# First full kernel for the DLRM tower: embedding gather, banded pairwise dot products on TensorE, and a three-layer MLP, hand-synchronised over five engines

A Trainium2 kernel in raw Bass, reviewed for correctness before it was run.

## The reference

~~~python
import numpy as np
import jax
import jax.numpy as jnp
def _softmax(x, axis=-1):
    return jax.nn.softmax(x, axis=axis)
def _gelu(x):
    return jax.nn.gelu(x, approximate=True)
def _silu(x):
    return jax.nn.silu(x)
def _sigmoid(x):
    return jax.nn.sigmoid(x)
def _layernorm(x, axis=-1, eps=1e-05):
    m = jnp.mean(x, axis=axis, keepdims=True)
    v = jnp.var(x, axis=axis, keepdims=True)
    return (x - m) / jnp.sqrt(v + eps)
def _scatter_add(tgt, idx, src, axis=0):
    return tgt.at[idx].add(src)
def _segment_sum(src, seg, n):
    return jax.ops.segment_sum(src, seg, n)
kernel_name = 'mk_dlrm_tower_d1_rec_r8_cfe735'
def setup_inputs(seed: int=0):
    np.random.seed(seed)
    _w = jnp.asarray
    def _rec_inputs():
        import jax
        import jax.numpy as jnp
        _tk = jax.random.key(seed)
        dense_ctx = jax.random.normal(jax.random.fold_in(_tk, 190), (512, 16), jnp.float32)
        ids = jnp.stack([jax.random.randint(jax.random.fold_in(_tk, 200 + f), (512,), 0, v, jnp.int32) for f, v in enumerate([1250, 125000, 12500, 12500, 12500, 125000, 125000, 12500, 1000, 1250, 1250, 125000, 1250, 1000, 1000, 12500, 125000, 1250, 12500, 125000, 1000, 125000, 1250, 1250, 125000, 1250, 12500, 125000, 125000, 1250, 125000, 12500, 125000, 125000, 1250, 125000, 1000, 1000, 12500, 12500, 12500, 12500, 1000, 1250, 1000, 1250, 1000, 1250, 1000, 12500])], axis=1)
        tbl_0 = 0.05 * jax.random.normal(jax.random.fold_in(_tk, 500 + 0), (1250, 16), jnp.float32)
        tbl_1 = 0.05 * jax.random.normal(jax.random.fold_in(_tk, 500 + 1), (125000, 16), jnp.float32)
        tbl_2 = 0.05 * jax.random.normal(jax.random.fold_in(_tk, 500 + 2), (12500, 16), jnp.float32)
        tbl_3 = 0.05 * jax.random.normal(jax.random.fold_in(_tk, 500 + 3), (12500, 16), jnp.float32)
        tbl_4 = 0.05 * jax.random.normal(jax.random.fold_in(_tk, 500 + 4), (12500, 16), jnp.float32)
        tbl_5 = 0.05 * jax.random.normal(jax.random.fold_in(_tk, 500 + 5), (125000, 16), jnp.float32)
        tbl_6 = 0.05 * jax.random.normal(jax.random.fold_in(_tk, 500 + 6), (125000, 16), jnp.float32)
        tbl_7 = 0.05 * jax.random.normal(jax.random.fold_in(_tk, 500 + 7), (12500, 16), jnp.float32)
        tbl_8 = 0.05 * jax.random.normal(jax.random.fold_in(_tk, 500 + 8), (1000, 16), jnp.float32)
        tbl_9 = 0.05 * jax.random.normal(jax.random.fold_in(_tk, 500 + 9), (1250, 16), jnp.float32)
        tbl_10 = 0.05 * jax.random.normal(jax.random.fold_in(_tk, 500 + 10), (1250, 16), jnp.float32)
        tbl_11 = 0.05 * jax.random.normal(jax.random.fold_in(_tk, 500 + 11), (125000, 16), jnp.float32)
        tbl_12 = 0.05 * jax.random.normal(jax.random.fold_in(_tk, 500 + 12), (1250, 16), jnp.float32)
        tbl_13 = 0.05 * jax.random.normal(jax.random.fold_in(_tk, 500 + 13), (1000, 16), jnp.float32)
        tbl_14 = 0.05 * jax.random.normal(jax.random.fold_in(_tk, 500 + 14), (1000, 16), jnp.float32)
        tbl_15 = 0.05 * jax.random.normal(jax.random.fold_in(_tk, 500 + 15), (12500, 16), jnp.float32)
        tbl_16 = 0.05 * jax.random.normal(jax.random.fold_in(_tk, 500 + 16), (125000, 16), jnp.float32)
        tbl_17 = 0.05 * jax.random.normal(jax.random.fold_in(_tk, 500 + 17), (1250, 16), jnp.float32)
        tbl_18 = 0.05 * jax.random.normal(jax.random.fold_in(_tk, 500 + 18), (12500, 16), jnp.float32)
        tbl_19 = 0.05 * jax.random.normal(jax.random.fold_in(_tk, 500 + 19), (125000, 16), jnp.float32)
        tbl_20 = 0.05 * jax.random.normal(jax.random.fold_in(_tk, 500 + 20), (1000, 16), jnp.float32)
        tbl_21 = 0.05 * jax.random.normal(jax.random.fold_in(_tk, 500 + 21), (125000, 16), jnp.float32)
        tbl_22 = 0.05 * jax.random.normal(jax.random.fold_in(_tk, 500 + 22), (1250, 16), jnp.float32)
        tbl_23 = 0.05 * jax.random.normal(jax.random.fold_in(_tk, 500 + 23), (1250, 16), jnp.float32)
        tbl_24 = 0.05 * jax.random.normal(jax.random.fold_in(_tk, 500 + 24), (125000, 16), jnp.float32)
        tbl_25 = 0.05 * jax.random.normal(jax.random.fold_in(_tk, 500 + 25), (1250, 16), jnp.float32)
        tbl_26 = 0.05 * jax.random.normal(jax.random.fold_in(_tk, 500 + 26), (12500, 16), jnp.float32)
        tbl_27 = 0.05 * jax.random.normal(jax.random.fold_in(_tk, 500 + 27), (125000, 16), jnp.float32)
        tbl_28 = 0.05 * jax.random.normal(jax.random.fold_in(_tk, 500 + 28), (125000, 16), jnp.float32)
        tbl_29 = 0.05 * jax.random.normal(jax.random.fold_in(_tk, 500 + 29), (1250, 16), jnp.float32)
        tbl_30 = 0.05 * jax.random.normal(jax.random.fold_in(_tk, 500 + 30), (125000, 16), jnp.float32)
        tbl_31 = 0.05 * jax.random.normal(jax.random.fold_in(_tk, 500 + 31), (12500, 16), jnp.float32)
        tbl_32 = 0.05 * jax.random.normal(jax.random.fold_in(_tk, 500 + 32), (125000, 16), jnp.float32)
        tbl_33 = 0.05 * jax.random.normal(jax.random.fold_in(_tk, 500 + 33), (125000, 16), jnp.float32)
        tbl_34 = 0.05 * jax.random.normal(jax.random.fold_in(_tk, 500 + 34), (1250, 16), jnp.float32)
        tbl_35 = 0.05 * jax.random.normal(jax.random.fold_in(_tk, 500 + 35), (125000, 16), jnp.float32)
        tbl_36 = 0.05 * jax.random.normal(jax.random.fold_in(_tk, 500 + 36), (1000, 16), jnp.float32)
        tbl_37 = 0.05 * jax.random.normal(jax.random.fold_in(_tk, 500 + 37), (1000, 16), jnp.float32)
        tbl_38 = 0.05 * jax.random.normal(jax.random.fold_in(_tk, 500 + 38), (12500, 16), jnp.float32)
        tbl_39 = 0.05 * jax.random.normal(jax.random.fold_in(_tk, 500 + 39), (12500, 16), jnp.float32)
        tbl_40 = 0.05 * jax.random.normal(jax.random.fold_in(_tk, 500 + 40), (12500, 16), jnp.float32)
        tbl_41 = 0.05 * jax.random.normal(jax.random.fold_in(_tk, 500 + 41), (12500, 16), jnp.float32)
        tbl_42 = 0.05 * jax.random.normal(jax.random.fold_in(_tk, 500 + 42), (1000, 16), jnp.float32)
        tbl_43 = 0.05 * jax.random.normal(jax.random.fold_in(_tk, 500 + 43), (1250, 16), jnp.float32)
        tbl_44 = 0.05 * jax.random.normal(jax.random.fold_in(_tk, 500 + 44), (1000, 16), jnp.float32)
        tbl_45 = 0.05 * jax.random.normal(jax.random.fold_in(_tk, 500 + 45), (1250, 16), jnp.float32)
        tbl_46 = 0.05 * jax.random.normal(jax.random.fold_in(_tk, 500 + 46), (1000, 16), jnp.float32)
        tbl_47 = 0.05 * jax.random.normal(jax.random.fold_in(_tk, 500 + 47), (1250, 16), jnp.float32)
        tbl_48 = 0.05 * jax.random.normal(jax.random.fold_in(_tk, 500 + 48), (1000, 16), jnp.float32)
        tbl_49 = 0.05 * jax.random.normal(jax.random.fold_in(_tk, 500 + 49), (12500, 16), jnp.float32)
        _rk = jax.random.fold_in(_tk, 7)
        W_top1 = 0.0283866 * jax.random.normal(jax.random.fold_in(_tk, 801), (1241, 512), jnp.float32)
        W_top2 = 0.0441942 * jax.random.normal(jax.random.fold_in(_tk, 802), (512, 256), jnp.float32)
        W_top3 = 0.0625 * jax.random.normal(jax.random.fold_in(_tk, 803), (256, 1), jnp.float32)
        b_top1 = jnp.zeros((512,), jnp.float32)
        b_top2 = jnp.zeros((256,), jnp.float32)
        return (dense_ctx, ids, tbl_0, tbl_1, tbl_2, tbl_3, tbl_4, tbl_5, tbl_6, tbl_7, tbl_8, tbl_9, tbl_10, tbl_11, tbl_12, tbl_13, tbl_14, tbl_15, tbl_16, tbl_17, tbl_18, tbl_19, tbl_20, tbl_21, tbl_22, tbl_23, tbl_24, tbl_25, tbl_26, tbl_27, tbl_28, tbl_29, tbl_30, tbl_31, tbl_32, tbl_33, tbl_34, tbl_35, tbl_36, tbl_37, tbl_38, tbl_39, tbl_40, tbl_41, tbl_42, tbl_43, tbl_44, tbl_45, tbl_46, tbl_47, tbl_48, tbl_49, W_top1, b_top1, W_top2, b_top2, W_top3)
    dense_ctx, ids, tbl_0, tbl_1, tbl_2, tbl_3, tbl_4, tbl_5, tbl_6, tbl_7, tbl_8, tbl_9, tbl_10, tbl_11, tbl_12, tbl_13, tbl_14, tbl_15, tbl_16, tbl_17, tbl_18, tbl_19, tbl_20, tbl_21, tbl_22, tbl_23, tbl_24, tbl_25, tbl_26, tbl_27, tbl_28, tbl_29, tbl_30, tbl_31, tbl_32, tbl_33, tbl_34, tbl_35, tbl_36, tbl_37, tbl_38, tbl_39, tbl_40, tbl_41, tbl_42, tbl_43, tbl_44, tbl_45, tbl_46, tbl_47, tbl_48, tbl_49, W_top1, b_top1, W_top2, b_top2, W_top3 = _rec_inputs()
    def _L0_rec_setup():
        import jax, jax.numpy as jnp
        import numpy as np
        _NUM_FIELDS = 50
        _I_IDX, _J_IDX = np.triu_indices(_NUM_FIELDS, k=1)
        key = jax.random.key(seed)
        x = jax.random.normal(key, (2048, _NUM_FIELDS, 16), dtype=jnp.float32)
        return {'x': x}
    _L0_rec_all = _L0_rec_setup()
    _L0_rec_in = {k: v for k, v in _L0_rec_all.items() if k in ()}
    del _L0_rec_all
    return {'dense_ctx': dense_ctx, 'ids': ids, 'tbl_0': tbl_0, 'tbl_1': tbl_1, 'tbl_2': tbl_2, 'tbl_3': tbl_3, 'tbl_4': tbl_4, 'tbl_5': tbl_5, 'tbl_6': tbl_6, 'tbl_7': tbl_7, 'tbl_8': tbl_8, 'tbl_9': tbl_9, 'tbl_10': tbl_10, 'tbl_11': tbl_11, 'tbl_12': tbl_12, 'tbl_13': tbl_13, 'tbl_14': tbl_14, 'tbl_15': tbl_15, 'tbl_16': tbl_16, 'tbl_17': tbl_17, 'tbl_18': tbl_18, 'tbl_19': tbl_19, 'tbl_20': tbl_20, 'tbl_21': tbl_21, 'tbl_22': tbl_22, 'tbl_23': tbl_23, 'tbl_24': tbl_24, 'tbl_25': tbl_25, 'tbl_26': tbl_26, 'tbl_27': tbl_27, 'tbl_28': tbl_28, 'tbl_29': tbl_29, 'tbl_30': tbl_30, 'tbl_31': tbl_31, 'tbl_32': tbl_32, 'tbl_33': tbl_33, 'tbl_34': tbl_34, 'tbl_35': tbl_35, 'tbl_36': tbl_36, 'tbl_37': tbl_37, 'tbl_38': tbl_38, 'tbl_39': tbl_39, 'tbl_40': tbl_40, 'tbl_41': tbl_41, 'tbl_42': tbl_42, 'tbl_43': tbl_43, 'tbl_44': tbl_44, 'tbl_45': tbl_45, 'tbl_46': tbl_46, 'tbl_47': tbl_47, 'tbl_48': tbl_48, 'tbl_49': tbl_49, 'W_top1': W_top1, 'b_top1': b_top1, 'W_top2': W_top2, 'b_top2': b_top2, 'W_top3': W_top3}
def reference(dense_ctx, ids, tbl_0, tbl_1, tbl_2, tbl_3, tbl_4, tbl_5, tbl_6, tbl_7, tbl_8, tbl_9, tbl_10, tbl_11, tbl_12, tbl_13, tbl_14, tbl_15, tbl_16, tbl_17, tbl_18, tbl_19, tbl_20, tbl_21, tbl_22, tbl_23, tbl_24, tbl_25, tbl_26, tbl_27, tbl_28, tbl_29, tbl_30, tbl_31, tbl_32, tbl_33, tbl_34, tbl_35, tbl_36, tbl_37, tbl_38, tbl_39, tbl_40, tbl_41, tbl_42, tbl_43, tbl_44, tbl_45, tbl_46, tbl_47, tbl_48, tbl_49, W_top1, b_top1, W_top2, b_top2, W_top3):
    import jax
    import jax.numpy as jnp
    def _L0_rec_ref(x):
        import jax, jax.numpy as jnp
        import numpy as np
        _NUM_FIELDS = 50
        _I_IDX, _J_IDX = np.triu_indices(_NUM_FIELDS, k=1)
        gram = jnp.einsum('bid,bjd->bij', x, x)
        return gram[:, _I_IDX, _J_IDX]
    e = jnp.stack([tbl_0[ids[:, 0]], tbl_1[ids[:, 1]], tbl_2[ids[:, 2]], tbl_3[ids[:, 3]], tbl_4[ids[:, 4]], tbl_5[ids[:, 5]], tbl_6[ids[:, 6]], tbl_7[ids[:, 7]], tbl_8[ids[:, 8]], tbl_9[ids[:, 9]], tbl_10[ids[:, 10]], tbl_11[ids[:, 11]], tbl_12[ids[:, 12]], tbl_13[ids[:, 13]], tbl_14[ids[:, 14]], tbl_15[ids[:, 15]], tbl_16[ids[:, 16]], tbl_17[ids[:, 17]], tbl_18[ids[:, 18]], tbl_19[ids[:, 19]], tbl_20[ids[:, 20]], tbl_21[ids[:, 21]], tbl_22[ids[:, 22]], tbl_23[ids[:, 23]], tbl_24[ids[:, 24]], tbl_25[ids[:, 25]], tbl_26[ids[:, 26]], tbl_27[ids[:, 27]], tbl_28[ids[:, 28]], tbl_29[ids[:, 29]], tbl_30[ids[:, 30]], tbl_31[ids[:, 31]], tbl_32[ids[:, 32]], tbl_33[ids[:, 33]], tbl_34[ids[:, 34]], tbl_35[ids[:, 35]], tbl_36[ids[:, 36]], tbl_37[ids[:, 37]], tbl_38[ids[:, 38]], tbl_39[ids[:, 39]], tbl_40[ids[:, 40]], tbl_41[ids[:, 41]], tbl_42[ids[:, 42]], tbl_43[ids[:, 43]], tbl_44[ids[:, 44]], tbl_45[ids[:, 45]], tbl_46[ids[:, 46]], tbl_47[ids[:, 47]], tbl_48[ids[:, 48]], tbl_49[ids[:, 49]]], axis=1)
    z = _L0_rec_ref(e)
    z = z.reshape(z.shape[0], -1)
    h = jnp.concatenate([z, dense_ctx], axis=1)
    h = jnp.maximum(h @ W_top1 + b_top1, 0.0)
    h = jnp.maximum(h @ W_top2 + b_top2, 0.0)
    y = h @ W_top3
    return y
_drawn_inputs = setup_inputs
def setup_inputs(seed=0):
    import zlib
    import numpy as np
    out = dict(_drawn_inputs(seed))
    spreads = {'b_top1': (0.0, 0.1), 'b_top2': (0.0, 0.1)}
    factors = {'tbl_0': 5.194,
     'tbl_1': 5.133,
     'tbl_2': 4.317,
     'tbl_3': 4.329,
     'tbl_4': 4.764,
     'tbl_5': 4.834,
     'tbl_6': 4.26,
     'tbl_7': 4.505,
     'tbl_8': 4.934,
     'tbl_9': 4.732,
     'tbl_10': 4.399,
     'tbl_11': 4.782,
     'tbl_12': 4.333,
     'tbl_13': 4.519,
     'tbl_14': 4.888,
     'tbl_15': 4.597,
     'tbl_16': 4.927,
     'tbl_17': 4.387,
     'tbl_18': 4.62,
     'tbl_19': 4.872,
     'tbl_20': 4.442,
     'tbl_21': 4.658,
     'tbl_22': 4.802,
     'tbl_23': 4.651,
     'tbl_24': 4.275,
     'tbl_25': 4.503,
     'tbl_26': 4.425,
     'tbl_27': 4.958,
     'tbl_28': 4.51,
     'tbl_29': 5.003,
     'tbl_30': 5.211,
     'tbl_31': 5.676,
     'tbl_32': 4.678,
     'tbl_33': 4.458,
     'tbl_34': 5.459,
     'tbl_35': 4.473,
     'tbl_36': 4.781,
     'tbl_37': 4.456,
     'tbl_38': 4.57,
     'tbl_39': 4.355,
     'tbl_40': 4.688,
     'tbl_41': 4.655,
     'tbl_42': 4.658,
     'tbl_43': 4.423,
     'tbl_44': 4.31,
     'tbl_45': 4.79,
     'tbl_46': 4.552,
     'tbl_47': 4.17,
     'tbl_48': 4.658,
     'tbl_49': 4.716}
    for name, (base, spread) in spreads.items():
        noise = np.random.default_rng([zlib.crc32(name.encode()), seed]).standard_normal(out[name].shape)
        drawn = base * np.exp(spread * noise) if base else spread * noise
        out[name] = jnp.asarray(drawn.astype(out[name].dtype))
    for name, factor in factors.items():
        out[name] = (out[name] * factor).astype(out[name].dtype)
    return out
~~~

## The kernel

A first version; none has passed the check yet.

The kernel gathers 50 embedding rows per sample, transposes them so that eight samples share the 128 contraction rows, and forms the pairwise dot products by multiplying against a block-diagonal copy. Four bands cover every pair once, so the products land directly in a `[128, 13, 512]` feature tile that also holds the dense context and a row of ones for the first bias. W_top1 is permuted on the host to match, with zero rows where a product is redundant. The MLP for one 128-sample chunk is interleaved with the gram steps of the next.

~~~python
import numpy as np
import concourse.bass as bass
from concourse import mybir
from contextlib import ExitStack
P = 128
FIELDS, DIM, BATCH = 50, 16, 512
GROUPS = P // DIM
LOCALS = BATCH // GROUPS
STEP = 4
STEPS = LOCALS // STEP
SLOTS = 32
CLASSES = 2
CHUNK = 128
CHUNKS = BATCH // CHUNK
SPC = STEPS // CHUNKS
H1, H2 = 512, 256
K1 = 13
SETS = {"A": (0, 13), "B": (13, 26), "C": (26, 39), "D": (39, 50)}
LEFT = list(range(0, 50)) + list(range(0, 13))
RIGHT = list(range(13, 50)) + list(range(26, 50))
RCOL = 64
BANDS = {"A": (0, LEFT[0:39]), "D": (39, LEFT[39:63]), "B": (64, RIGHT[0:37]), "C": (101, RIGHT[37:61])}
def field_order(sizes):
    return sorted(range(len(sizes)), key=lambda f: (-sizes[f], f))
def w1_rows(order):
    pair = {}
    n = 0
    for i in range(FIELDS):
        for j in range(i + 1, FIELDS):
            pair[(i, j)] = n
            n += 1
    rows = -np.ones((P, K1), np.int64)
    for name, (lo, hi) in SETS.items():
        first, members = BANDS[name]
        for c in range(hi - lo):
            for r, m in enumerate(members):
                a, b = order[m], order[lo + c]
                key = (min(a, b), max(a, b))
                if key in pair:
                    rows[first + r, c] = pair.pop(key)
    assert not pair
    for k in range(DIM + 1):
        rows[125 + k % 3, k // 3] = n + k
    return rows
def build(nc, table, idx, offs, ident_in, rest_in, corner_in, w1_in, w2_in, b2_in, w3_in, out):
    fp32, i32 = mybir.dt.float32, mybir.dt.int32
    ALU, ACT = mybir.AluOpType, mybir.ActivationFunctionType
    with ExitStack() as ctx:
        def sb(name, shape, dt=fp32):
            return ctx.enter_context(nc.sbuf_tensor(name, shape, dt))
        def ps(name, shape):
            return ctx.enter_context(nc.psum_tensor(name, shape, fp32))
        def sem(name):
            return ctx.enter_context(nc.semaphore(name))
        NG = CLASSES * STEPS * GROUPS
        ids = sb("ids", [P, NG], i32)
        off = sb("off", [P, NG], i32)
        rows = sb("rows", [P, NG], i32)
        emb = sb("emb", [P, STEPS, CLASSES, GROUPS * DIM])
        ident = sb("ident", [P, P])
        xt = sb("xt", [P, STEPS, STEP, 128])
        NB = 4
        bd = sb("bd", [P, NB, GROUPS, STEP, FIELDS])
        z = sb("z", [P, K1, BATCH])
        w1 = sb("w1", [P, K1, H1])
        w2 = sb("w2", [P, H1 // P, H2])
        b2 = sb("b2", [P, H2])
        w3 = sb("w3", [P, H2])
        h1 = sb("h1", [P, H1])
        h1t = sb("h1t", [P, H1 // P, CHUNK])
        h2 = sb("h2", [P, H2])
        h2w = sb("h2w", [P, H2])
        y = sb("y", [P, CHUNKS])
        tr = ps("tr", [P, 2, CLASSES, P])
        gram = ps("gram", [P, 2, STEP, 256])
        h1p = ps("h1p", [P, H1])
        h1tp = ps("h1tp", [P, H1 // P, CHUNK])
        h2p = [tr]
        s_idx = sem("s_idx"); s_rows = sem("s_rows"); s_id = sem("s_id")
        s_rest = sem("s_rest"); s_w1 = sem("s_w1"); s_w2 = sem("s_w2")
        s_gat = [sem(f"s_gat{k}") for k in range(STEPS)]
        s_zero = sem("s_zero"); s_tr = sem("s_tr"); s_xt = sem("s_xt")
        s_bd = [sem(f"s_bd{k}") for k in range(NB)]
        s_gram = sem("s_gram"); s_zd = sem("s_zd"); s_zc = sem("s_zc"); s_zab = sem("s_zab")
        s_h1 = sem("s_h1"); s_relu = sem("s_relu"); s_h1t = sem("s_h1t"); s_h1c = sem("s_h1c")
        s_h2 = sem("s_h2"); s_ch = sem("s_ch"); s_y = sem("s_y"); s_out = sem("s_out")
        h2ps = ps("h2ps", [P, H2])
        block = ctx.enter_context(nc.Block())
        def gram_at(first, n, k, width, lo, cols):
            v = gram[first:first + n, k % 2, :, 0:GROUPS * width]
            return v.rearrange("p b (o j) -> p b o j", j=width)[:, :, :, lo:lo + cols]
        def z_at(first, n, k, cols):
            v = z[first:first + n, 0:cols, k * STEP * GROUPS:(k + 1) * STEP * GROUPS]
            return v.rearrange("p c (b o) -> p b o c", o=GROUPS)
        @block.gpsimd
        def _(pool):
            pool.wait_ge(s_rows, 1)
            for k in range(STEPS):
                for c in range(CLASSES):
                    for o in range(GROUPS):
                        n = (k * CLASSES + c) * GROUPS + o
                        pool.indirect_dma_start(
                            out=emb[:, k, c, o * DIM:(o + 1) * DIM], out_offset=None, in_=table[:, :],
                            in_offset=bass.IndirectOffsetOnAxis(ap=rows[:, n:n + 1], axis=0)).then_inc(s_gat[k], 16)
        def store(sp, c):
            if c < 0:
                return
            sp.wait_ge(s_y, c + 1)
            sp.dma_start(out[c * CHUNK:(c + 1) * CHUNK, :], y[:, c:c + 1]).then_inc(s_out, 16)
        @block.sync
        def _(sp):
            sp.dma_start(ids[:, :], idx).then_inc(s_idx, 16)
            sp.dma_start(off[:, :], offs).then_inc(s_idx, 16)
            sp.dma_start(ident[:, :], ident_in).then_inc(s_id, 16)
            sp.dma_start(z[125:128, :, :], rest_in[0:3]).then_inc(s_rest, 16)
            sp.dma_start(z[63:64, :, :], rest_in[3:4]).then_inc(s_rest, 16)
            sp.dma_start(z[39:63, 11:13, :], corner_in).then_inc(s_rest, 16)
            sp.dma_start(w1[:, :, :], w1_in).then_inc(s_w1, 16)
            sp.dma_start(w2[:, :, :], w2_in).then_inc(s_w2, 16)
            sp.dma_start(b2[:, :], b2_in.partition_broadcast(P)).then_inc(s_w2, 16)
            sp.dma_start(w3[:, :], w3_in.partition_broadcast(P)).then_inc(s_w2, 16)
            for k in range(STEPS):
                if k < NB:
                    sp.wait_ge(s_zero, k + 1)
                else:
                    sp.wait_ge(s_gram, k - NB + 1)
                sp.wait_ge(s_xt, k + 1)
                for o in range(GROUPS):
                    g = slice(o * DIM, (o + 1) * DIM)
                    sp.dma_start(bd[g, k % NB, o, :, :], xt[g, k, :, 13:63]).then_inc(s_bd[k % NB], 16)
                if k % SPC == 0 and k:
                    store(sp, k // SPC - 2)
            store(sp, CHUNKS - 2)
            store(sp, CHUNKS - 1)
            sp.wait_ge(s_out, 16 * CHUNKS)
        @block.tensor
        def _(pe):
            def top1(c, ks):
                if c == 0 and ks[0] == 0:
                    pe.wait_ge(s_w1, 16)
                    pe.wait_ge(s_rest, 48)
                if ks[0] == 0:
                    pe.wait_ge(s_zab, SPC * (c + 1))
                    if c:
                        pe.wait_ge(s_relu, c)
                for k in ks:
                    mm = nc.tensor.matmul(h1p[:, :], z[:, k, c * CHUNK:(c + 1) * CHUNK], w1[:, k, :],
                                          start=k == 0, stop=k == K1 - 1)
                if ks[-1] == K1 - 1:
                    mm.then_inc(s_h1, 1)
            def turn(c):
                pe.wait_ge(s_relu, c + 1)
                if c:
                    pe.wait_ge(s_h1c, c)
                for m in range(H1 // P):
                    mm = nc.tensor.transpose(h1tp[:, m, :], h1[:, m * P:(m + 1) * P], ident[:, :])
                mm.then_inc(s_h1t, 1)
            def top2(c):
                if c == 0:
                    pe.wait_ge(s_w2, 48)
                pe.wait_ge(s_h1c, c + 1)
                if c:
                    pe.wait_ge(s_y, c)
                for m in range(H1 // P):
                    mm = nc.tensor.matmul(h2ps[:, :], h1t[:, m, :], w2[:, m, :], start=m == 0, stop=m == H1 // P - 1)
                mm.then_inc(s_h2, 1)
            pe.wait_ge(s_id, 16)
            for k in range(STEPS):
                c = k // SPC - 1
                pe.wait_ge(s_gat[k], 16 * CLASSES * GROUPS)
                if k >= 2:
                    pe.wait_ge(s_xt, k - 1)
                for q in range(CLASSES):
                    mm = nc.tensor.transpose(tr[:, k % 2, q, :], emb[:, k, q, :], ident[:, :])
                mm.then_inc(s_tr, 1)
                if c >= 0:
                    if k % SPC < 3:
                        top1(c, [list(range(0, 5)), list(range(5, 9)), list(range(9, 13))][k % SPC])
                    else:
                        turn(c)
                pe.wait_ge(s_bd[k % NB], 16 * GROUPS * (k // NB + 1))
                if k >= 2:
                    pe.wait_ge(s_zab, k - 1)
                for b in range(STEP):
                    nc.tensor.matmul(gram[0:63, k % 2, b, 0:192], xt[:, k, b, 0:63], bd[:, k % NB, :, b, 26:50],
                                     start=True, stop=True)
                    mm = nc.tensor.matmul(gram[64:125, k % 2, b, 0:208], xt[:, k, b, RCOL:RCOL + 61],
                                          bd[:, k % NB, :, b, 0:26], start=True, stop=True)
                mm.then_inc(s_gram, 1)
                if c >= 0 and k % SPC == 3:
                    top2(c)
            c = CHUNKS - 1
            top1(c, list(range(K1)))
            turn(c)
            top2(c)
        @block.scalar
        def _(act):
            def relu(c):
                act.wait_ge(s_h1, c + 1)
                if c:
                    act.wait_ge(s_h1t, c)
                nc.scalar.activation(h1[:, :], h1p[:, :], ACT.Relu).then_inc(s_relu, 1)
            for k in range(STEPS):
                act.wait_ge(s_tr, k + 1)
                for q, lo, n, to in ((0, 0, 32, 0), (0, 0, 13, 50), (0, 13, 19, RCOL), (0, 26, 6, RCOL + 37),
                                     (1, 0, 18, 32), (1, 0, 18, RCOL + 19), (1, 0, 18, RCOL + 43)):
                    src = tr[:, k % 2, q, :].rearrange("p (b f) -> p b f", f=SLOTS)
                    cp = nc.scalar.copy(xt[:, k, :, to:to + n], src[:, :, lo:lo + n])
                cp.then_inc(s_xt, 1)
                if k % SPC == 2 and k > SPC:
                    relu(k // SPC - 1)
                act.wait_ge(s_gram, k + 1)
                for p0, n, j, lo, under in ((0, 39, 24, 11, s_zd), (64, 37, 26, 0, s_zc)):
                    act.wait_ge(under, k + 1)
                    cp = nc.scalar.copy(z_at(p0, n, k, 13), gram_at(p0, n, k, j, lo, 13))
                cp.then_inc(s_zab, 1)
            relu(CHUNKS - 1)
        @block.vector
        def _(dve):
            dve.wait_ge(s_idx, 32)
            nc.vector.tensor_tensor(rows[:, :], ids[:, :], off[:, :], ALU.add).then_inc(s_rows, 1)
            for k in range(NB):
                nc.vector.memset(bd[:, k], 0.0).then_inc(s_zero, 1)
            chain = [0]
            def h1_copy(c):
                dve.wait_ge(s_h1t, c + 1)
                if c:
                    dve.wait_ge(s_h2, c)
                nc.vector.tensor_copy(h1t[:, :, :], h1tp[:, :, :]).then_inc(s_h1c, 1)
            def last(c):
                dve.wait_ge(s_h2, c + 1)
                if c == 0:
                    dve.wait_ge(s_w2, 48)
                if c:
                    dve.wait_ge(s_y, c)
                nc.vector.tensor_tensor(h2[:, :], h2ps[:, :], b2[:, :], ALU.add).then_inc(s_ch, 1)
                dve.wait_ge(s_ch, c + 1)
                nc.vector.scalar_tensor_tensor(out=h2w[:, :], in0=h2[:, :], scalar=0.0, in1=w3[:, :],
                                               op0=ALU.max, op1=ALU.mult, accum_out=y[:, c:c + 1]).then_inc(s_y, 1)
            for k in range(STEPS):
                if k % SPC == 3 and k > SPC:
                    h1_copy(k // SPC - 1)
                dve.wait_ge(s_gram, k + 1)
                nc.vector.tensor_copy(z_at(32, 31, k, 11), gram_at(32, 31, k, 24, 0, 11)).then_inc(s_zd, 1)
                nc.vector.tensor_copy(z_at(96, 29, k, 13), gram_at(96, 29, k, 26, 13, 13)).then_inc(s_zc, 1)
                if k % SPC == 3 and k > SPC:
                    last(k // SPC - 1)
            h1_copy(CHUNKS - 1)
            last(CHUNKS - 1)
def kernel(**inputs):
    import concourse.bacc as bacc
    from concourse.bass_utils import run_bass_kernel_spmd as run
    nc = bacc.Bacc("TRN2", target_bir_lowering=False, num_devices=1)
    tables = [np.asarray(inputs[f"tbl_{f}"]) for f in range(FIELDS)]
    sizes = [t.shape[0] for t in tables]
    order = field_order(sizes)
    starts = np.concatenate([[0], np.cumsum([sizes[f] for f in order])])
    ids = np.asarray(inputs["ids"])
    idx = np.zeros((P, STEPS, CLASSES, GROUPS), np.int32)
    offs = np.zeros((P, STEPS, CLASSES, GROUPS), np.int32)
    grouped = ids.reshape(STEPS, STEP, GROUPS, FIELDS)
    for pos, f in enumerate(order):
        c, slot = pos // SLOTS, pos % SLOTS
        for b in range(STEP):
            idx[b * SLOTS + slot, :, c, :] = grouped[:, b, :, f]
            offs[b * SLOTS + slot, :, c, :] = starts[pos]
    dense = np.asarray(inputs["dense_ctx"])
    rest = np.zeros((4, K1, BATCH), np.float32)
    for k in range(DIM):
        rest[k % 3, k // 3] = dense[:, k]
    rest[DIM % 3, DIM // 3] = 1.0
    w = np.concatenate([np.asarray(inputs["W_top1"]), np.asarray(inputs["b_top1"])[None], np.zeros((1, H1), np.float32)])
    arrays = {
        "table": np.concatenate([tables[f] for f in order], axis=0),
        "idx": idx.reshape(P, -1),
        "offs": offs.reshape(P, -1),
        "ident": np.eye(P, dtype=np.float32),
        "rest": rest,
        "corner": np.zeros((24, 2, BATCH), np.float32),
        "w1": np.ascontiguousarray(w[w1_rows(order)]),
        "w2": np.ascontiguousarray(np.asarray(inputs["W_top2"]).reshape(H1 // P, P, H2).transpose(1, 0, 2)),
        "b2": np.asarray(inputs["b_top2"]),
        "w3": np.ascontiguousarray(np.asarray(inputs["W_top3"]).reshape(-1)),
    }
    aps = [nc.dram_tensor("in_" + n, a.shape, mybir.dt.from_np(a.dtype), kind="ExternalInput").ap() for n, a in arrays.items()]
    out = nc.dram_tensor("out", (BATCH, 1), mybir.dt.float32, kind="ExternalOutput").ap()
    build(nc, *aps, out)
    r = run(nc, [{"in_" + n: a for n, a in arrays.items()}], core_ids=[0])
    return r.results[0]["out"]
~~~

## The check

The check is the build for the chip, then a run in the instruction-level simulator with its race detector on. The run must end, and the outputs must be finite and agree with the reference within bounds. The ways it can end:

A. it passes
B. a data race: two accesses to the same memory (SBUF, PSUM or DRAM) that nothing orders, a PSUM bank conflict among them
C. a semaphore race: a wait that different increments can meet, or an increment or clear that is not ordered with a wait and can change what the wait sees
D. deadlock or hang: instructions wait on each other for ever, whether the build finds the cycle, the simulator stops, or the run times out
E. NaN or inf turns up in an output or on the way
F. wrong values: finite, but they differ from the reference by more than the check allows
G. a read of memory that was never written or still holds another tile's data, or an access out of bounds
H. the build refuses the kernel: no space, an operand or instruction that the hardware rules do not allow, or a check of the builder such as low-precision accumulation
I. the chip stops the program with an error

## The review, before the run

**Layout.** `bd` is filled from `xt[g, k, :, 13:63]`, so its column j holds position 13+j for j<37 and position j-37 after that.
- Columns 26:50 are set D (11) then set A (13). This matches `lo` 0 and 11 in the width-24 reads.
- Columns 0:26 are B then C. This matches `lo` 0 and 13 in the width-26 reads.
- The seven `xt` copies fill columns 0–62 and 64–124 in the order of LEFT and RIGHT. Columns 63 and 125–127 are never read.
- The bands cover A×ABC, D×D, A×D, B×BCD and C×CD, and `assert not pair` backs that up. Index -1 selects the zero row of `w`. The bias is row 1241, matched by `rest[1, 5] = 1.0`.

**z.** DVE writes rows 32–62 (columns 0–10) and 96–124 (all 13). ACT then overwrites rows 0–38 and 64–100 behind `act.wait_ge(under, k + 1)`. DMAs fill rows 125–127, row 63 and `z[39:63, 11:13]`, none of which overlaps an engine write. Every element is written. `top1` waits `s_rest` 48 and `s_zab` 4(c+1). Later steps write other columns.

**tr (one bank, both slots).** PE writing step k could collide with ACT reading step k-1, because the explicit wait covers only k-2. At step k-1, however, PE passed the `s_bd` wait, whose DMAs were issued after `sp.wait_ge(s_xt, k)`. ACT had therefore finished. Safe, by transitivity through the DMA.

**gram (four banks, two per slot).** PE reuses a slot after `s_zab >= k-1`, and ACT's increment follows both DVE copies. ACT and DVE share banks within a step:
- ACT on partitions 0–38 starts after `s_zd`, so only DVE on 96–124 can overlap it, in another quadrant.
- ACT on 64–100 starts after `s_zc`.
- By the Trainium skill's PSUM page, collisions are per bank × 32-partition quadrant, so this is legal. A checker that works by whole bank would object.
- Each gram matmul is its own start/stop group, so a later start in the same bank clears only bits.

**bd.** Memset precedes the DMA through `s_zero`. Reuse waits `s_gram >= k-3`. Each use adds 8×16 = 128, and PE waits 128·(k//4+1). The next round is issued only after PE consumed the last, so no wait can be met by the wrong increments.

**MLP.**
- `h1p`: `top1(c)` waits `s_relu >= c`.
- `h1`: `relu(c)` waits `s_h1t >= c`.
- `h1tp`: `turn(c)` waits `s_h1c >= c`.
- `h1t`: `h1_copy(c)` waits `s_h2 >= c`.
- `h2ps`: `top2(c)` waits `s_y >= c`.
- `h2` and `h2w`: `s_ch` and `s_y` order the same-engine read-after-write and reuse.

**Deadlock.** For chunk 0, PE runs `top1` at k=4,5,6. ACT runs `relu(0)` at k=6 before its gram wait. PE runs `turn(0)` at k=7 before gram 7, DVE runs `h1_copy(0)` before waiting for gram 7, and PE runs `top2(0)` after gram 7. DVE's `last(0)` follows its z copies. SP stores chunk 0 only at k=8. Chunks 1 and 2 repeat this and the tail is serial. Final counts agree: `s_zab` 16, `s_y` 4, `s_out` 64.

**Gather.** 16 DMAs per step give 256 on `s_gat[k]`, which PE waits for. Row numbers stay near 1.94 million, below 2^24, so the DVE integer add is exact. Unused slots fetch row 0.

**Space and operands.** SBUF needs about 140.5 KiB per partition. PSUM needs all 8 banks, with no matmul output crossing a bank. Starts at 32 and 96 take 31 and 29 partitions; the start at 64 takes 37 in the copy and 61 in the matmul. Patterns have at most three free dimensions.

**Numerics.** Everything is fp32, with no division or exponent.

**Least trust.** First, the concurrent ACT and DVE reads of one gram bank in different quadrants. Second, the fp32 matmul into `gram[64:125]`, and `accum_out` on `scalar_tensor_tensor`, which must sum with addition from zero. Each has a supporting rule or ordinary use, and none gives a concrete failure.

Chances: A 0.64, B 0.12, C 0.02, D 0.03, E 0.01, F 0.06, G 0.03, H 0.08, I 0.01.
Forecast: A

## The result

The version passed the check.

## Why

The version passed, and no other run is shown. The reasons below come from the code, and the slips named are not run.

**`tr`, one bank for both slots.** `[P, 2, CLASSES, P]` in fp32 is 2 KiB per partition, so step k's transposes share a bank with ACT's reads of step k-1. The wait `pe.wait_ge(s_xt, k - 1)` covers only step k-2. The missing step is ordered indirectly. At step k-1 PE waited on `s_bd`, and SP issued those DMAs after `sp.wait_ge(s_xt, k + 1)`, which at trip k-1 means `s_xt >= k`. ACT raises `s_xt` on its last copy out of `tr`. Moving the next step's transposes ahead of that `s_bd` wait would open a bank conflict.

**`gram`, two banks per slot.** PE's reuse waits `s_zab >= k-1`, so step k-2 has been read. ACT raises `s_zab` only after waiting for `s_zd` and `s_zc`, so one count covers both readers. Within a step, ACT on partitions 0–38 can overlap only the DVE copy on 96–124, which is another quadrant. Its copy on 64–100 waits for `s_zc`. Dropping the `under` waits would let ACT and DVE read one bank and quadrant together.

**`z`, overlapping writes.** DVE writes rows 32–38 and 96–100 with values belonging to neighbouring bands. ACT then replaces them behind `act.wait_ge(under, k + 1)`. In the other order wrong products would stay there, and unordered they could.

**`z`, cells without a product.** Row 63 and `z[39:63, 11:13]` meet zero weights in `w1`, but the matmul still reads them. The `rest_in[3:4]` and `corner_in` DMAs write them, and `pe.wait_ge(s_rest, 48)` counts all three loads. Without those loads, the matmul would read memory that was never written.

**`bd`.** Each use adds 8 × 16 = 128 to its own semaphore, and PE waits `16 * GROUPS * (k // NB + 1)`. Refilling waits `s_gram >= k-3`, so PE has finished with the buffer. The DMAs rewrite only the diagonal blocks, so the zeros from the memset last for all four rounds.

**Blocking order.** SP both feeds `bd` and waits for `y`. At k = 8 it calls `store(sp, 0)`, and `last(0)` needs only gram steps up to k = 7, whose DMAs are already issued. With `k // SPC - 1` instead, SP would at k = 4 wait for `last(0)` before issuing the `bd` DMAs of steps 5 to 7 that it needs. That would be a deadlock.

**Numbers.** The column index `k*32 + b*8 + o` in `z_at` matches `ids.reshape(STEPS, STEP, GROUPS, FIELDS)`. `pair.pop(key)` gives each of the 1225 pairs one weight row, and `assert not pair` proves that none is left out. The largest row number is about 1.94 million, below 2^24. `h2p = [tr]` is never used, so the second layer has its own bank in `h2ps`.

**Not settled.** Nothing shows whether ACT and DVE ever read one `gram` bank at the same moment in the simulator. The pass gives no error margin and no time.

## On a chip

The pass leaves the real timing of the ACT and DVE reads of one `gram` bank open. The Trainium skill's PSUM page measured such accesses in different quadrants of a bank as clean on trn2, but this kernel has no chip run shown. Nothing shown gives its fp32 matmul error or its speed there.

## The review in hindsight

The forecast was right. The step that decided it was the one on `tr`. The review did not stop at `pe.wait_ge(s_xt, k - 1)`, which alone leaves step k-1 uncovered, but followed PE's `s_bd` wait back through the DMA to `sp.wait_ge(s_xt, k + 1)` and closed the conflict.

It also separated the `gram` readers by quadrant and by the two `under` waits, rather than calling any shared bank a fault. It said openly that a whole-bank checker would object. The pass raised no such objection, though it does not show that the two reads overlapped.

The doubts it listed last, the matmul into `gram[64:125]` and the sum in `accum_out`, were both answered, for the simulator, by the agreeing output. No real flaw stands out.

## What to carry to other kernels

When a direct wait looks one step short, follow the other waits on the same engine back through the DMAs they count before calling a race; an indirect chain can order accesses as well if every link waits for a completion, but it can break if the code is reordered. In PSUM, count sharing by bank and 32-partition quadrant, and check each concurrent pair of engines that way. Where a padded layout meets zero weights, check that every padded cell is written, because a matmul reads it anyway.
